# A change to a kernel

A Trainium2 kernel in raw Bass. Each change is traced through the code before it is run; then its result is given, and at the end why.

## The kernel

This version passes the check below. Parts that the changes do not touch are left out, as marked.

~~~python
from contextlib import ExitStack
import concourse.bass as bass
import numpy as np
from concourse import mybir
F32 = mybir.dt.float32
BF16 = mybir.dt.bfloat16
F32R = mybir.dt.float32r
I32 = mybir.dt.int32
ALU = mybir.AluOpType
ACT = mybir.ActivationFunctionType
AX_X = mybir.AxisListType.X
AX_XY = mybir.AxisListType.XY
P = 128
LN_EPS = 1e-5
DEN_EPS = 1e-6
C_IDENT = 0
C_CAUSAL = 128
C_HEAD8 = 256
C_BLOCK = 264
C_KEEP = 536
C_STRICT = 568
C_IOTA = 696
C_EYE7 = 712
C_TRASH = 904
C_WIDTH = 968
def constants(batch_tiles, tiles):
    c = np.zeros((P, C_WIDTH), np.float32)
    p = np.arange(P)[:, None]
# ... lines 29 to 40 left out
def at_least(eng, sem, count):
    if isinstance(count, int) and count <= 0:
        return
    eng.wait_ge(sem, count)
def pipeline(eng, tiles, depth, turn_tiles, step, loop=True):
    def peeled(its):
        for it in its:
            step(it, it % turn_tiles, it // turn_tiles, lambda lag, it=it: 0 <= it - lag < tiles)
    if not loop:
        peeled(range(tiles + depth))
        return
    peeled(range(turn_tiles))
    with eng.Fori(1, tiles // turn_tiles) as turn:
        for u in range(turn_tiles):
            step(turn_tiles * turn + u, u, turn, lambda lag: True)
    peeled(range(tiles, tiles + depth))
class Buffers:
    def __init__(self, nc, stack):
        self.nc, self.stack = nc, stack
    def sb(self, name, shape, dt=F32):
        return self.stack.enter_context(self.nc.sbuf_tensor(name, shape, dt))
    def ps(self, name, shape=(P, 512), dt=F32):
        return self.stack.enter_context(self.nc.psum_tensor(name, list(shape), dt))
    def sem(self, name):
        return self.stack.enter_context(self.nc.semaphore(name))
class Shared:
    def __init__(self, buffers):
        self.buffers, self.made = buffers, {}
    def sem(self, name):
        if name not in self.made:
            self.made[name] = self.buffers.sem(name)
        return self.made[name]
def linear_attention(nc, core, x_in, wqkT, wvT, woT, bqk, bv, bo, rwT, rb):
    x, xn_all, cst, NT = core.x, core.xn, core.cst, core.NT
    NH, DH = 16, 16
    KD = 2
    LX, LA, LB, LC, LD, LE = 0, 1, 2, 3, 4, 5
    GT, NG = core.GT, NT // core.GT
    DONE = (GT - 1 + LE) % GT
    with ExitStack() as stack:
        B = Buffers(nc, stack)
# ... lines 82 to 84 left out
        routing = Routing(core, B, "a_", 0)
# ... lines 86 to 111 left out
        xr = B.sb("a_xr", [P, 2, 256])
# ... lines 113 to 115 left out
        loaded = B.sem("a_loaded")
# ... lines 117 to 147 left out
        xr_kept = B.sem("a_xr_kept")
# ... lines 149 to 153 left out
        N_LOADS = 9
        with nc.Block() as block:
            @block.sync
            def _(sp):
                def tokens(b):
                    sp.dma_start(x[:, 8 * b:8 * b + 8, :],
                                 x_in[1024 * b:1024 * b + 1024, :].rearrange("(t p) d -> p t d", p=P)).then_inc(x_here, 16)
                tokens(0)
                sp.dma_start(cst[:, :], core.cst_dram).then_inc(loaded, 16)
                for dst, src in ((wqk, wqkT), (wv, wvT), (wo, woT), (rw, rwT)):
                    sp.dma_start(dst[:, :, :], src.rearrange("(k p) n -> p k n", p=P)).then_inc(loaded, 16)
                sp.dma_start(bias_qk[:, :], bqk.rearrange("(g p) -> p g", p=P), allow_slow_non_contiguous=True).then_inc(loaded, 16)
                for dst, src, width in ((bias_v, bv, 256), (bias_o, bo, 256), (bias_r, rb, 16)):
                    sp.dma_start(dst[:, :], src[None, :].to_broadcast([P, width])).then_inc(loaded, 16)
                sp.wait_ge(x_here, 16)
                for b in range(1, 4):
                    tokens(b)
                sp.wait_ge(zero_made, 1)
                slots = core.NE * core.CAP
                sp.dma_start(core.slots_dram[0:slots, :].rearrange("(p a b) d -> p a (b d)", p=P, b=10),
                             zero[:, :].unsqueeze(1).to_broadcast([P, slots // P // 10, 2560])).then_inc(core.zeroed, 16)
            @block.gpsimd
            def _(pool):
                pool.memset(zero[:, :], 0.0).then_inc(zero_made, 1)
                pool.memset(core.minus_half[:, :], -0.5).then_inc(made, 1)
                pool.memset(state[:, :, :], 0.0).then_inc(made, 1)
                pool.memset(vaug[:, :, :, :], 1.0).then_inc(made, 1)
                pool.wait_ge(made, 3)
                pool.wait_ge(loaded, 16 * N_LOADS)
                FROM = GT + DONE + 3
                def step(it, u, turn, live):
                    par = u % 2
                    if live(LX):
                        i = it
                        at_least(pool, ln_chain, 3 * i + 3)
                        pool.tensor_tensor(rstd[:, par:par + 1], mv[:, par, 1:2], core.minus_half[:, :], ALU.pow).then_inc(ln_rstd, 1)
                    if live(LA):
                        i = it - LA
                        q = (par + LA) % 2
                        at_least(pool, phi_ready, i + 1)
                        at_least(pool, s_psum, 4 * (i - 1))
                        for half in range(2):
                            ins = pool.tensor_tensor(
                                qbd[:, q, half, :, :],
                                phi[:, q, half:half + 1, :].to_broadcast([P, 8, P]),
                                cst[:, C_HEAD8:C_HEAD8 + 8].unsqueeze(2).to_broadcast([P, 8, P]), ALU.mult)
                        ins.then_inc(qbd_ready, 1)
                    if live(LC):
                        i = it - LC
                        q = (par + LC) % 2
                        at_least(pool, x_chain, 5 * i + 5)
                        pool.tensor_tensor(rstd2[:, q:q + 1], mv2[:, q, 1:2], core.minus_half[:, :], ALU.pow).then_inc(r_rstd, 1)
                    if live(LC):
                        i = it - LC
                        q = (par + LC) % 2
                        at_least(pool, xr_ready, i + 1)
                        pool.tensor_copy(xn_all[:, i, :], xr[:, q, :]).then_inc(xr_kept, 1)
                    k = it - FROM
                    if k >= 0:
                        if k == 0:
                            pool.wait_ge(core.zeroed, 16)
                        pool.wait_ge(xr_kept, k + 1)
                        routing.scatter(pool, k)
                pipeline(pool, NT, LE, GT, step, loop=False)
                for i in range(NT + LE - FROM, NT):
                    pool.wait_ge(xr_kept, i + 1)
                    routing.scatter(pool, i)
                routing.wait_scattered(pool)
            @block.scalar
            def _(act):
                act.wait_ge(loaded, 16 * N_LOADS)
                def step(it, u, turn, live):
                    par = u % 2
                    if live(LA):
                        i, q = it - LA, (par + LA) % 2
                        at_least(act, xlnT_psum, i + 1)
                        at_least(act, v_psum, i - 1)
                        act.activation(xlnT[:, q, :, :], b_t[:, 0:256].rearrange("p (k t) -> p k t", k=KD), ACT.Copy).then_inc(xlnT_ready, 1)
                    if live(LC):
                        i = it - LC
                        at_least(act, oT_psum, i + 1)
                        at_least(act, y_psum, i)
                        act.activation(oT[:, :, :], b_c[:, 0:256].rearrange("p (k t) -> p k t", k=KD), ACT.Copy).then_inc(oT_ready, 1)
                    if live(LA):
                        i, q = it - LA, (par + LA) % 2
                        at_least(act, qk_psum, i + 1)
                        at_least(act, phi_ready, i - 1)
                        for g in range(4):
                            act.activation(er[:, q, 0, g, :], b_qk[:, P * g:P * g + P], ACT.Exp, bias=bias_qk[:, g:g + 1])
                        for g in range(4):
                            ins = act.activation(er[:, q, 1, g, :], b_qk[:, P * g:P * g + P], ACT.Relu, bias=bias_qk[:, g:g + 1])
                        ins.then_inc(er_ready, 1)
                    if live(LD):
                        i = it - LD
                        at_least(act, xrT_psum, i + 1)
                        at_least(act, logits_psum, i)
                        act.activation(xrT[:, :, :], b_t[:, 256:512].rearrange("p (k t) -> p k t", k=KD), ACT.Copy).then_inc(xrT_ready, 1)
                    if live(LB):
                        i = it - LB
                        at_least(act, k_psum, i + 1)
                        at_least(act, st_psum, i)
                        act.activation(ktok[:, :], b_v[:, 256:512], ACT.Copy).then_inc(ktok_ready, 1)
                    if u == DONE + 2 and live(LE + GT + 1):
                        routing.exponentials(act, turn - 1)
                pipeline(act, NT, LE, GT, step)
                routing.exponentials(act, NG - 1)
            @block.tensor
            def _(pe):
                pe.wait_ge(loaded, 16 * N_LOADS)
                pe.wait_ge(made, 3)
                def scores(it, par, live, g):
                    if live(LB):
                        i, q, half = it - LB, (par + LB) % 2, g // 2
                        if g == 0:
                            at_least(pe, phi_ready, i + 1)
                            at_least(pe, qbd_ready, i + 1)
                        at_least(pe, s_ready, 4 * i + g - 1)
                        pe.matmul(b_s[g % 2][:, :], phi[:, q, 2 + half, :],
                                  qbd[:, q, half, 4 * (g % 2):4 * (g % 2) + 4, :],
                                  start=True, stop=True).then_inc(s_psum, 1)
# ... lines 274 to 373 left out
            def _(dve):
                dve.wait_ge(loaded, 16 * N_LOADS)
                dve.wait_ge(made, 3)
                routing.prepare(dve)
                def variance(src, st, m, chain, done):
                    dve.memset(tick[:, 0:1], 0.0)
                    dve.bn_stats(st, src).then_inc(chain, 1)
                    at_least(dve, chain, done + 1)
                    dve.memset(tick[:, 1:2], 0.0)
                    dve.bn_aggr(m, st).then_inc(chain, 1)
                    at_least(dve, chain, done + 2)
                    dve.tensor_scalar(m[:, 1:2], m[:, 1:2], LN_EPS, None, ALU.add).then_inc(chain, 1)
                def mask(it, live, g):
                    if live(LB):
                        i = it - LB
                        at_least(dve, s_psum, 4 * i + g + 1)
                        at_least(dve, o_psum, i)
                        dve.tensor_tensor(sc[:, 4 * g:4 * g + 4, :],
                                          b_s[g % 2][:, :].rearrange("p (h t) -> p h t", h=4),
                                          cst[:, C_CAUSAL:C_CAUSAL + P].unsqueeze(1).to_broadcast([P, 4, P]),
                                          ALU.mult).then_inc(s_ready, 1)
                counts = b_st[:, 288:512]
                def route(k, u, turn, live):
                    if u == DONE and k >= 4 and live(LE + GT - 1):
                        routing.vector(dve, turn - 1, routing.CHOOSE[k - 4])
                    if u == DONE + 1 and k < 4 and live(LE + GT):
                        routing.vector(dve, turn - 1, routing.CHOOSE[8 + k])
                    if u == DONE + 2 and k >= 4 and live(LE + GT + 1):
                        routing.vector(dve, turn - 1, routing.PLACE[k - 4])
                    if u == DONE + 3 and k < 10 and live(LE + GT + 2):
                        routing.vector(dve, turn - 1, routing.PLACE[8 + k])
                def step(it, u, turn, live):
# ... lines 406 to 458 left out
                    if live(LB):
                        i, q = it - LB, (par + LB) % 2
                        at_least(dve, o_psum, i + 1)
                        ops = b_o[:, 0:272].rearrange("p (h e) -> p h e", h=NH)
                        dve.tensor_scalar(den[:, :], ops[:, :, DH], DEN_EPS, None, ALU.max).then_inc(o_chain, 1)
                        at_least(dve, o_chain, 2 * i + 1)
                        dve.reciprocal(rec[:, :], den[:, :]).then_inc(o_chain, 1)
# ... lines 466 to 492 left out
class Routing:
    CHOOSE = range(1, 13)
    TAKE_COUNTS = range(13, 15)
    PLACE = range(15, 33)
    STEPS = 32
    def __init__(self, core, buffers, name, call):
        B, NT, NE, GT = buffers, core.NT, core.NE, core.GT
        self.core, self.first = core, NT // GT * call
# ... lines 501 to 510 left out
        self.which = B.sb(name + "r_which", [P, 2, GT])
# ... lines 512 to 515 left out
        self.gap = B.sb(name + "r_gap", [P, 2, GT])
        self.total = B.sb(name + "r_total", [P, GT])
        self.scatter_at = B.sb(name + "r_scatter_at", [P, 2, NT], I32)
        sem = core.shared.sem
        self.chain = sem("r_chain")
        self.chosen = sem("r_chosen")
        self.exp_ready = sem("r_exp_ready")
        self.counts_psum = sem("r_counts_psum")
        self.slots_ready = sem("r_slots_ready")
        self.scattered = sem("r_scattered")
    def prepare(self, dve):
        dve.tensor_copy(self.strict[:, :], self.core.cst[:, C_STRICT:C_STRICT + P])
        dve.memset(self.ones[:, :], 1.0)
        dve.memset(self.hot_pad[:, :], 0.0)
        dve.memset(self.base[:, :], 0.0)
    def vector(self, dve, g, n, at=None):
        core = self.core
        NE, GT, NT, CAP = core.NE, core.GT, core.NT, core.CAP
        SLOTS = NE * CAP
        wide = [P, GT, NE]
        tiles = bass.ds(g * GT, GT)
        iota = core.cst[:, C_IOTA:C_IOTA + NE].unsqueeze(1).to_broadcast(wide)
        trash = core.cst[:, C_TRASH:C_TRASH + 2 * NT].rearrange("p (r t) -> p r t", r=2)[:, :, tiles]
        key, eq, rest, hot, which, top = self.key, self.eq, self.rest, self.hot, self.which, self.top
        pos, kept, gate, gap, total, where = self.pos, self.kept, self.gate, self.gap, self.total, self.where
        if n > 1:
            dve.wait_ge(self.chain, self.STEPS * (g + self.first) + n - 1)
        if n <= 11:
            r, part = (0, n) if n <= 6 else (1, n - 6)
# ... lines 545 to 559 left out
        elif n == 13:
            dve.wait_ge(self.counts_psum, g + self.first + 1)
            ins = dve.tensor_tensor(key[:, :, :], at[:, 0:NE * GT].rearrange("p (t e) -> p t e", e=NE),
                                    self.base[:, :].unsqueeze(1).to_broadcast(wide), ALU.add)
# ... lines 564 to 579 left out
        elif n == 24:
            dve.tensor_scalar(self.scatter_at[:, :, tiles], where[:, :, :], float(SLOTS), None, ALU.add).then_inc(self.slots_ready, 1)
            ins = dve.scalar_tensor_tensor(core.gather_at[:, :, tiles], pos[:, :, :], float(SLOTS), kept[:, :, :], ALU.add, ALU.mult)
        elif n == 25:
            dve.wait_ge(self.exp_ready, g + self.first + 1)
            ins = dve.tensor_scalar(total[:, :], gap[:, 1, :], 1.0, None, ALU.add)
        elif n == 26:
# ... lines 587 to 600 left out
        if n == 12:
            dve.wait_ge(self.chain, self.STEPS * (g + self.first) + n)
            dve.tensor_tensor(gap[:, 0, :], top[:, 1, :], top[:, 0, :], ALU.subtract).then_inc(self.chosen, 1)
    def exponentials(self, act, g):
        act.wait_ge(self.chosen, g + self.first + 1)
        act.activation(self.gap[:, 1, :], self.gap[:, 0, :], ACT.Exp).then_inc(self.exp_ready, 1)
    def count(self, pe, g, at):
        NE, GT = self.core.NE, self.core.GT
        width = NE * (GT + 1)
        pe.wait_ge(self.chosen, g + self.first + 1)
        pe.matmul(at[:, 0:width], self.strict[:, :], self.hot_pad[:, NE * GT:NE * GT + width], start=True, stop=False)
        for back in range(1, GT + 1):
            ins = pe.matmul(at[:, 0:width], self.ones[:, :], self.hot_pad[:, NE * (GT - back):NE * (GT - back) + width],
                            start=False, stop=(back == GT))
        ins.then_inc(self.counts_psum, 1)
    def wait_counts_taken(self, pe, g):
        pe.wait_ge(self.chain, self.STEPS * (g + self.first) + 14)
    def scatter(self, pool, i):
        core = self.core
        pool.wait_ge(self.slots_ready, i // core.GT + self.first + 1)
        for r in range(2):
            pool.indirect_dma_start(
                out=core.slots_dram[:, :], out_offset=bass.IndirectOffsetOnAxis(ap=self.scatter_at[:, r, i:i + 1], axis=0),
                in_=core.xn[:, i, :], in_offset=None).then_inc(self.scattered, 16)
    def wait_scattered(self, pool):
        core = self.core
        pool.wait_ge(self.scattered, 16 * 2 * core.GT * (self.first + core.NT // core.GT))
def experts(nc, core, w1, b1, w2, b2, name, call):
    NE, CAP = core.NE, core.CAP
    D, F = w1.shape[1], w1.shape[2]
    KD, KF, TS = D // P, F // P, CAP // P
    HALF = CAP // 2
    LT, LM = 0, 1
    BEFORE = NE * call
    with ExitStack() as stack:
        B = Buffers(nc, stack)
        w1b = B.sb(name + "e_w1", [P, KD, F])
        w1_high = B.sb(name + "e_w1_high", [P, KD, F], F32R)
        w1_low = B.sb(name + "e_w1_low", [P, KD, F], F32R)
        w2b = B.sb(name + "e_w2", [P, KF, D])
        w2_high = B.sb(name + "e_w2_high", [P, KF, D], F32R)
        w2_low = B.sb(name + "e_w2_low", [P, KF, D], F32R)
        b1b = B.sb(name + "e_b1", [P, 2, KF])
        b2b = B.sb(name + "e_b2", [P, 2, D])
        tok = B.sb(name + "e_tok", [P, 2, TS, D])
        tokT_high = B.sb(name + "e_tokT_high", [P, 2, KD, CAP], F32R)
        tokT_low = B.sb(name + "e_tokT_low", [P, 2, KD, CAP], F32R)
        RING = 4
        h = B.sb(name + "e_h", [P, RING, CAP])
        hT_high = B.sb(name + "e_hT_high", [P, KF, CAP], F32R)
        hT_low = B.sb(name + "e_hT_low", [P, KF, CAP], F32R)
        y = B.sb(name + "e_y", [P, 2, TS, D])
        psum, bank = core.psum, core.bank
        w1_loaded = core.shared.sem("e_w1_loaded")
        w2_loaded = core.shared.sem("e_w2_loaded")
        b2_loaded = [core.shared.sem(f"e_b2_loaded{u}") for u in range(2)]
        tok_loaded = [core.shared.sem(f"e_tok_loaded{u}") for u in range(2)]
        w1_halved = core.shared.sem("e_w1_halved")
        w1_split = core.shared.sem("e_w1_split")
        w2_halved = core.shared.sem("e_w2_halved")
        w2_split = core.shared.sem("e_w2_split")
# ... lines 662 to 672 left out
        T_AFTER = [1, 3, 5]
        T_GROUPS = [(6, [(0, 0, 4)]), (7, [(1, 0, 4)]), (6, [(0, 4, TS - 4), (1, 4, TS - 4)])]
        def turns(eng, depth, step):
            first = 4
            for it in range(first):
                step(it, it % 2, it // 2, lambda lag, it=it: 0 <= it - lag < NE)
            with eng.Fori(first // 2, NE // 2) as turn:
                for u in range(2):
                    step(2 * turn + u, u, turn, lambda lag: True)
            for it in range(NE, NE + depth):
                step(it, it % 2, it // 2, lambda lag, it=it: 0 <= it - lag < NE)
        with nc.Block() as block:
            @block.sync
            def _(sp):
                def step(it, u, turn, live):
                    if live(0):
                        e, g = it, it + BEFORE
                        at_least(sp, tokT_psum, 3 * (g - 1))
                        sp.dma_start(tok[:, u, :, :], core.slots_dram[bass.ds(e * CAP, CAP), :].rearrange("(p t) d -> p t d", t=TS)).then_inc(tok_loaded[u], 16)
                        at_least(sp, w1_split, g)
                        sp.dma_start(w1b[:, :, :], w1[bass.ds(e, 1), :, :].rearrange("o (k p) f -> p (o k) f", p=P)).then_inc(w1_loaded, 16)
                        sp.dma_start(b1b[:, u, :], b1[bass.ds(e, 1), :, :].rearrange("o p c -> (o p) c")).then_inc(w1_loaded, 16)
                        at_least(sp, y_ready, TS * (g - 1))
                        sp.dma_start(b2b[:, u, :], b2[bass.ds(e, 1), :].to_broadcast([P, D])).then_inc(b2_loaded[u], 16)
                        at_least(sp, w2_split, g)
                        sp.dma_start(w2b[:, :, :], w2[bass.ds(e, 1), :, :].rearrange("o (c p) d -> p (o c) d", p=P)).then_inc(w2_loaded, 16)
                    if live(2):
                        e, g = it - 2, it - 2 + BEFORE
                        at_least(sp, y_ready, TS * (g + 1))
                        sp.dma_start(core.expert_out[bass.ds(e * CAP, CAP), :].rearrange("(p t) d -> p t d", t=TS), y[:, u, :, :]).then_inc(y_stored[u], 16)
                turns(sp, 2, step)
                for u in range(2):
                    sp.wait_ge(y_stored[u], 16 * (NE // 2) * (call + 1))
            @block.gpsimd
            def _(pool):
                def step(it, u, turn, live):
                    e, g = it, it + BEFORE
                    pool.wait_ge(w1_halved, g + 1)
                    pool.tensor_tensor(w1_low[:, :, :], w1b[:, :, :], w1_high[:, :, :].bitcast(F32), ALU.subtract).then_inc(w1_split, 1)
                    pool.wait_ge(w2_halved, g + 1)
                    pool.tensor_tensor(w2_low[:, :, :], w2b[:, :, :], w2_high[:, :, :].bitcast(F32), ALU.subtract).then_inc(w2_split, 1)
                turns(pool, 0, step)
            @block.tensor
            def _(pe):
                def transposes(g, u, turn, n):
                    b, runs = T_GROUPS[n]
                    if n == 0:
                        pe.wait_ge(tok_loaded[u], 16 * ((turn + BEFORE // 2) + 1))
                    at_least(pe, tokT_ready, 3 * g + n - 1 if n != 1 else 3 * g - 1)
                    at = 0
                    for k, t0, m in runs:
                        for t in range(t0, t0 + m):
                            ins = pe.transpose(bank[b][:, at:at + P], tok[:, u, t, P * k:P * k + P], ident)
                            at += P
                    ins.then_inc(tokT_psum, 1)
                def step(it, u, turn, live):
                    if not live(LM):
                        for n in range(3):
                            transposes(it + BEFORE, u, turn, n)
                        return
                    e, g, v = it - LM, it - LM + BEFORE, 1 - u
                    pe.wait_ge(w1_split, g + 1)
                    pe.wait_ge(tokT_ready, 3 * (g + 1))
                    for c in range(KF):
                        at_least(pe, h_made, KF * g + c - 1)
                        f = slice(P * c, P * c + P)
                        for half in range(2):
                            s = slice(HALF * half, HALF * half + HALF)
                            for k in range(KD):
                                out = bank[2 * (c % 2) + half][:, 0:HALF]
                                high, low = w1_high[:, k, f], w1_low[:, k, f]
                                pe.matmul(out, high, tokT_high[:, v, k, s], start=(k == 0), stop=False)
                                pe.matmul(out, high, tokT_low[:, v, k, s], start=False, stop=False)
                                ins = pe.matmul(out, low, tokT_high[:, v, k, s], start=False, stop=(k == KD - 1))
                        ins.then_inc(h_psum, 1)
                        if live(LT) and c in T_AFTER:
                            transposes(it + BEFORE, u, turn, T_AFTER.index(c))
                    pe.wait_ge(w2_split, g + 1)
                    def product(t, chunks):
                        s = slice(P * t, P * t + P)
                        for c in chunks:
                            if t == 0 or c == KF - 1:
                                pe.wait_ge(h_split, KF * g + c + 1)
                            out = bank[4 + t % 2][:, 0:D]
                            high, low = hT_high[:, c, s], hT_low[:, c, s]
                            pe.matmul(out, high, w2_high[:, c, :], start=(c == 0), stop=False)
                            pe.matmul(out, high, w2_low[:, c, :], start=False, stop=False)
                            ins = pe.matmul(out, low, w2_high[:, c, :], start=False, stop=(c == KF - 1))
                        return ins
                    at_least(pe, y_ready, TS * g)
                    for t in range(2):
                        product(t, range(KF - 1))
                    for t in range(2):
                        product(t, [KF - 1]).then_inc(y_psum, 1)
                    for t in range(2, TS):
                        at_least(pe, y_ready, TS * g + t - 1)
                        product(t, range(KF)).then_inc(y_psum, 1)
                turns(pe, 1, step)
            @block.scalar
            def _(act):
                def step(it, u, turn, live):
                    if live(LM):
                        e, g, v = it - LM, it - LM + BEFORE, 1 - u
                        act.wait_ge(w2_loaded, 16 * (g + 1))
                        at_least(act, y_psum, TS * g)
                        act.activation(w2_high[:, :, :], w2b[:, :, :], ACT.Copy).then_inc(w2_halved, 1)
                        for c in range(KF + 1):
                            if c < KF:
                                act.wait_ge(h_psum, KF * g + c + 1)
                                at_least(act, h_split, KF * g + c - RING + 1)
                                act.activation(h[:, c % RING, :].rearrange("p (a b) -> p a b", a=2), psum[:, 2 * (c % 2):2 * (c % 2) + 2, 0:HALF],
                                               ACT.Gelu, bias=b1b[:, v, c:c + 1]).then_inc(h_made, 1)
                            if c >= 1:
                                act.wait_ge(h_made, KF * g + c)
                                act.activation(hT_high[:, c - 1, :], h[:, (c - 1) % RING, :], ACT.Copy).then_inc(h_high, 1)
                    if live(0):
                        e, g = it, it + BEFORE
                        act.wait_ge(w1_loaded, 32 * (g + 1))
                        at_least(act, h_psum, KF * g)
                        act.activation(w1_high[:, :, :], w1b[:, :, :], ACT.Copy).then_inc(w1_halved, 1)
                turns(act, 1, step)
            @block.vector
            def _(dve):
                def transposed(g, u, n):
                    b, runs = T_GROUPS[n]
                    dve.wait_ge(tokT_psum, 3 * g + n + 1)
                    k0, t0, m = runs[0]
                    if len(runs) == 1:
                        at, src = (slice(None), u, k0, slice(P * t0, P * (t0 + m))), bank[b][:, 0:P * m]
                    else:
                        at = (slice(None), u, slice(None), slice(P * t0, P * (t0 + m)))
                        src = bank[b][:, 0:KD * P * m].rearrange("p (k s) -> p k s", k=KD)
                    dve.tensor_copy(tokT_high[at], src).then_inc(tokT_chain, 1)
                    dve.wait_ge(tokT_chain, 3 * g + n + 1)
                    dve.tensor_tensor(tokT_low[at], src, tokT_high[at].bitcast(F32), ALU.subtract).then_inc(tokT_ready, 1)
                def step(it, u, turn, live):
                    if not live(LM):
                        for n in range(3):
                            transposed(it + BEFORE, u, n)
                    else:
                        e, g = it - LM, it - LM + BEFORE
                        for c in range(KF):
                            dve.wait_ge(h_high, KF * g + c + 1)
                            dve.tensor_tensor(hT_low[:, c, :], h[:, c % RING, :], hT_high[:, c, :].bitcast(F32), ALU.subtract).then_inc(h_split, 1)
                            if live(LT) and c in T_AFTER:
                                transposed(it + BEFORE, u, T_AFTER.index(c))
                    if live(LM):
                        e, g, v = it - LM, it - LM + BEFORE, 1 - u
                        before = turn - 1 if u == 0 else turn
                        at_least(dve, y_stored[v], 16 * (before + BEFORE // 2))
                        dve.wait_ge(b2_loaded[v], 16 * (before + 1 + BEFORE // 2))
                        for t in range(TS):
                            dve.wait_ge(y_psum, TS * g + t + 1)
                            dve.tensor_tensor(y[:, v, t, :], bank[4 + t % 2][:, 0:D], b2b[:, v, :], ALU.add).then_inc(y_ready, 1)
                turns(dve, 1, step)
class Gathered:
    RING = 4
    def __init__(self, core, buffers, name, call):
        self.core, self.turns, self.tiles = core, core.NT // self.RING * call, core.NT * call
        self.rows = buffers.sb(name + "g_rows", [P, self.RING, 2, 256])
        self.fetched = [core.shared.sem(f"g_fetched{u}") for u in range(self.RING)]
        self.added = core.shared.sem("g_added")
    def gather(self, pool, i):
        core, R = self.core, self.RING
        if i >= R:
            pool.wait_ge(self.added, 2 * (i - R + 1 + self.tiles))
        for r in range(2):
            pool.indirect_dma_start(
                out=self.rows[:, i % R, r, :], out_offset=None, in_=core.expert_out[:, :],
                in_offset=bass.IndirectOffsetOnAxis(ap=core.gather_at[:, r, i:i + 1], axis=0)).then_inc(self.fetched[i % R], 16)
    def add(self, dve, turn, u, i):
        x = self.core.x
        dve.wait_ge(self.fetched[u], 32 * (turn + 1 + self.turns))
        for r in range(2):
            dve.scalar_tensor_tensor(x[:, i, :], self.rows[:, u, r, :], self.core.weight[:, r, bass.ds(i, 1)], x[:, i, :],
                                     ALU.mult, ALU.add).then_inc(self.added, 1)
            dve.wait_ge(self.added, 2 * (i + self.tiles) + r + 1)
def combine(nc, core, out):
    NT, x, R = core.NT, core.x, Gathered.RING
    with ExitStack() as stack:
        B = Buffers(nc, stack)
        rows_in = Gathered(core, B, "c_", 1)
        stored = B.sem("c_stored")
        with nc.Block() as block:
            @block.gpsimd
            def _(pool):
                for i in range(NT):
                    rows_in.gather(pool, i)
            @block.vector
            def _(dve):
                with dve.Fori(0, NT // R) as turn:
                    for u in range(R):
                        rows_in.add(dve, turn, u, R * turn + u)
            @block.sync
            def _(sp):
                with sp.Fori(0, NT // R) as turn:
                    sp.wait_ge(rows_in.added, 2 * (R * (turn + 1) + rows_in.tiles))
                    sp.dma_start(out[bass.ds(turn * R * P, R * P), :].rearrange("(t p) d -> p t d", p=P),
                                 x[:, bass.ds(turn * R, R), :]).then_inc(stored, 16)
                sp.wait_ge(stored, 16 * (NT // R))
def nystrom_attention(nc, core, wqkT, wvT, woT, bqk, bv, bo, rwT, rb):
    x, xn_all, cst, NT = core.x, core.xn, core.cst, core.NT
    KD, BT = 2, 8
    NB = NT // BT
    PR = 8
    ITERS = 6
    SIM1, SIM2, SIM3 = 1.0 / 64, 1.0 / 1024, 1.0 / 64
    with ExitStack() as stack:
        B = Buffers(nc, stack)
# ... lines 882 to 929 left out
        xr = B.sb("n_xr", [P, 2, 256])
        xrT = B.sb("n_xrT", [P, KD, P])
        psum, bank = core.psum, core.bank
        routing = Routing(core, B, "n_", 1)
# ... lines 934 to 940 left out
        S = {name: B.sem("n_" + name) for name in names}
        ident = cst[:, C_IDENT:C_IDENT + P]
        eye = [cst[:, C_EYE7 + 64 * n:C_EYE7 + 64 * n + 64].unsqueeze(1).to_broadcast([P, 4, 64]) for n in range(3)]
        TOP, LOW = slice(0, 64), slice(64, P)
        X_PER, Y_PER = 1 + 3 * ITERS - 1, 1 + ITERS
        def x_count(b, n, what):
            return X_PER * b + (1 if n < 0 else 1 + 3 * n + what + 1)
        def y_count(b, n):
            return Y_PER * b + n + 2
        def first(b):
            return isinstance(b, int) and b == 0
        SLOTS = 2 * (BT - 1) + 7
        def stages(slot, project, b):
            for lag, stage in ((2, "normalise"), (3, "transpose"), (5, "v"), (4, "qk"), (0, "add"), (1, "stats"), (6, "sums")):
                t, odd = divmod(slot - lag, 2)
                if not odd and 0 <= t < BT:
                    project(b, t, stage)
        def batches(eng, project, pairs, inverse, rows, loop=True):
            def tail(b, step):
                if not first(b + 1):
                    rows(b, BT + step)
            def body(b, more):
                pairs(b, "open")
                tail(b - 1, 0)
                if eng is nc.tensor:
                    pairs(b, "landmarks")
                    pairs(b, 0)
                    tail(b - 1, 1)
                else:
                    tail(b - 1, 1)
                    pairs(b, 0)
                    pairs(b, "landmarks")
                pairs(b, 1)
                tail(b - 1, 2)
                for step in range(2, PR):
                    pairs(b, step)
                if more:
                    stages(0, project, b + 1)
                pairs(b, PR)
                if more:
                    stages(1, project, b + 1)
                pairs(b, "close")
                if more:
                    stages(2, project, b + 1)
                pairs(b, PR + 1)
                for slot in range(3 * ITERS + 1):
                    for group in range(2):
                        inverse(b, (slot + 2) // 3 - 1, (slot + 2) % 3, group)
                    if more:
                        stages(slot + 3, project, b + 1)
                for step in range(BT):
                    rows(b, step)
            for slot in range(SLOTS):
                stages(slot, project, 0)
            body(0, True)
            if loop:
                with eng.Fori(1, NB - 1) as b:
                    body(b, True)
            else:
                for b in range(1, NB - 1):
                    body(b, True)
            body(NB - 1, False)
            for step in range(3):
                tail(NB - 1, step)
        with nc.Block() as block:
            @block.sync
            def _(sp):
                for dst, src in ((wqk, wqkT), (wv, wvT), (wo, woT), (rw, rwT)):
                    sp.dma_start(dst[:, :, :], src.rearrange("(k p) n -> p k n", p=P)).then_inc(S["loaded"], 16)
                sp.dma_start(bias_qk[:, :], bqk.rearrange("(g p) -> p g", p=P), allow_slow_non_contiguous=True).then_inc(S["loaded"], 16)
                sp.dma_start(bias_v[:, :], bv[None, :].to_broadcast([P, 256])).then_inc(S["loaded"], 16)
                sp.dma_start(bias_o[:, :], bo[None, :].to_broadcast([P, 256])).then_inc(S["loaded"], 16)
                sp.dma_start(bias_r[:, :], rb[None, :].to_broadcast([P, 16])).then_inc(S["loaded"], 16)
            @block.gpsimd
            def _(pool):
                AHEAD = 2
                pool.memset(p_blk[:, :, :], 0.0).then_inc(S["made"], 1)
                pool.memset(q3_blk[:, :, :], 0.0).then_inc(S["made"], 1)
                pool.memset(z_blk[:, :, :], 0.0).then_inc(S["made"], 1)
                pool.wait_ge(S["made"], 3)
                pool.memset(z_blk[TOP, :, 16:17], 1.0).then_inc(S["made"], 1)
                pool.memset(z_blk[LOW, :, 33:34], 1.0).then_inc(S["made"], 1)
                def project(b, t, stage):
                    if stage == "stats":
                        pool.wait_ge(S["ln_chain"], 3 * (BT * b + t) + 3)
                        pool.tensor_tensor(rstd[:, :], mv[:, 1:2], core.minus_half[:, :], ALU.pow).then_inc(S["rstd_ready"], 1)
                        if BT * b + t + AHEAD < NT:
                            rows_in.gather(pool, BT * b + t + AHEAD)
                def pairs(b, step):
                    if step == 2:
                        pool.wait_ge(S["sums_ready"], 2 * BT * b + 2 * BT)
                        at_least(pool, S["s1_psum"], 2 * BT * b)
                        for k in range(KD):
                            ins = pool.tensor_tensor(k_blk[:, k, :, :], k_sum[:, k:k + 1, :].to_broadcast([P, 8, 64]),
                                                     cst[:, C_HEAD8:C_HEAD8 + 8].unsqueeze(2).to_broadcast([P, 8, 64]), ALU.mult)
                        ins.then_inc(S["k_blk_ready"], 1)
                        pool.tensor_copy(qT[:, :, :], q_next[:, :, :]).then_inc(S["q_moved"], 1)
                def inverse(b, n, what, group):
                    tile, odd = divmod(3 * (n + 1) + what - 3, 2)
                    if group == 1 and not odd and 0 <= tile < BT and b > 0:
                        send(BT * (b - 1) + tile)
                def rows(b, step):
                    if 0 <= step - 2 < BT:
                        i = BT * b + step - 2
                        pool.wait_ge(S["x_chain"], 5 * i + 5)
                        pool.tensor_tensor(rstd2[:, :], mv2[:, 1:2], core.minus_half[:, :], ALU.pow).then_inc(S["r_rstd"], 1)
                        pool.wait_ge(S["xr_ready"], i + 1)
                        pool.tensor_copy(xn_all[:, i, :], xr[:, step % 2, :]).then_inc(S["xr_kept"], 1)
                def send(i):
                    pool.wait_ge(S["xr_kept"], i + 1)
                    routing.scatter(pool, i)
                for i in range(AHEAD):
                    rows_in.gather(pool, i)
                batches(pool, project, pairs, inverse, rows, loop=False)
                for i in range(NT - BT, NT):
                    send(i)
                routing.wait_scattered(pool)
            @block.scalar
            def _(act):
                act.wait_ge(S["loaded"], 16 * 8)
                act.wait_ge(S["made"], 5)
                def project(b, t, stage):
                    i = BT * b + t
                    if stage == "transpose":
                        act.wait_ge(S["xlnT_psum"], i + 1)
                        at_least(act, S["v_psum"], i - 1)
# ... lines 1067 to 1118 left out
                    def exponentials(half):
                        if step < BT:
                            act.wait_ge(S["s1_shifted"], 2 * (BT * b + step) + half + 1)
                            at_least(act, S["e1T_psum"], 2 * (BT * b + max(step - 1, 0)))
                            act.activation(e1[:, step % 2, 8 * half:8 * half + 8, :], s1[:, half, :, :], ACT.Exp, scale=SIM1).then_inc(S["e1_ready"], 1)
# ... lines 1124 to 1143 left out
            def _(pe):
                pe.wait_ge(S["loaded"], 16 * 8)
                pe.wait_ge(S["made"], 5)
                def project(b, t, stage):
# ... lines 1148 to 1298 left out
                def row_logits(i):
                    pe.wait_ge(S["xrT_ready"], i + 1)
                    for k in range(KD):
                        ins = pe.matmul(bank[6][:, 256:272], xrT[:, k, :], rw[:, k, :], start=(k == 0), stop=(k == KD - 1))
                    ins.then_inc(S["logits_psum"], 1)
# ... lines 1304 to 1306 left out
            def _(dve):
                dve.wait_ge(S["loaded"], 16 * 8)
                dve.wait_ge(S["made"], 5)
                routing.prepare(dve)
                def variance(src, st, m, chain, done):
                    dve.memset(tick[:, 0:1], 0.0)
                    dve.bn_stats(st, src).then_inc(chain, 1)
                    at_least(dve, chain, done + 1)
                    dve.memset(tick[:, 1:2], 0.0)
                    dve.bn_aggr(m, st).then_inc(chain, 1)
                    at_least(dve, chain, done + 2)
                    dve.tensor_scalar(m[:, 1:2], m[:, 1:2], LN_EPS, None, ALU.add).then_inc(chain, 1)
                def project(b, t, stage):
                    i, u = BT * b + t, t % 2
# ... lines 1321 to 1342 left out
                ROUTE = {2: range(1, 5), 3: range(5, 9), 4: range(9, 13), 6: range(13, 19), 7: range(19, 25),
                         8: range(25, 29), PR + 1: range(29, 33)}
                def pairs(b, step):
# ... lines 1346 to 1380 left out
                    if step < PR:
# ... lines 1382 to 1385 left out
                        at_least(dve, S["e3_ready"], PR * b)
                        dve.tensor_scalar(neg3[:, step:step + 1], max3[:, step:step + 1], -SIM3, None, ALU.mult).then_inc(S["neg3_ready"], 1)
                    if 1 <= step <= PR:
                        n, u = PR * b + step - 1, (step - 1) % 2
# ... lines 1390 to 1418 left out
                def rows(b, step):
# ... lines 1420 to 1451 left out
                    if 0 <= step - 2 < BT:
# ... lines 1453 to 1455 left out
                        at_least(dve, S["xr_kept"], BT * b + max(step - 3, 0))
                        dve.tensor_scalar(xr[:, u, :], x[:, i, :], mv2[:, 0:1], rstd2[:, :], ALU.subtract, ALU.mult).then_inc(S["xr_ready"], 1)
                    if 0 <= step - 3 < BT:
                        i = BT * b + step - 3
# ... lines 1460 to 1467 left out
def build_program(nc, a, out):
    with ExitStack() as stack:
        B = Buffers(nc, stack)
        core = Core()
        core.NT, core.NE, core.CAP, core.GT = 32, 16, 640, 8
        slots, spare = core.NE * core.CAP, 2 * core.NT * P
        core.x = B.sb("x_tokens", [P, core.NT, 256])
        core.cst = B.sb("const", [P, C_WIDTH])
        core.cst_dram = a["const"]
        core.minus_half = B.sb("minus_half", [P, 1])
        core.gather_at = B.sb("gather_at", [P, 2, core.NT], I32)
        core.weight = B.sb("gate_weight", [P, 2, core.NT])
        core.psum = B.ps("psum", [P, 8, 512])
        core.bank = [core.psum[:, i, :] for i in range(8)]
        core.slots_dram = nc.dram_tensor("slots_dram", [slots + spare, 256], F32, kind="Internal").ap()
        core.expert_out = nc.dram_tensor("expert_out", [slots, 256], F32, kind="Internal").ap()
        core.zeroed = B.sem("zeroed")
        core.shared = Shared(B)
        with ExitStack() as tokens:
            core.xn = Buffers(nc, tokens).sb("xn_tokens_a", [P, core.NT, 256])
            linear_attention(nc, core, a["x"], a["a_wqkT"], a["a_wvT"], a["a_woT"], a["a_bqk"], a["a_bv"], a["a_bo"],
                             a["rwT"], a["rb"])
        experts(nc, core, a["w1"], a["b1"], a["w2"], a["b2"], "f_", 0)
        with ExitStack() as tokens:
            core.xn = Buffers(nc, tokens).sb("xn_tokens_b", [P, core.NT, 256])
            nystrom_attention(nc, core, a["n_wqk"], a["n_wv"], a["n_wo"], a["n_bqk"], a["n_bv"], a["n_bo"],
                              a["rwT"], a["rb"])
        experts(nc, core, a["w1"], a["b1"], a["w2"], a["b2"], "g_", 1)
        combine(nc, core, out)
def kernel(**inputs):
    import concourse.bacc as _bacc
    from concourse.bass_utils import run_bass_kernel_spmd as _run
    z = {k.removeprefix("L0_"): np.asarray(v) for k, v in inputs.items()}
    wqkv, bqkv = z["attn_b_Wqkv"], z["attn_b_bqkv"]
# ... lines 1502 to 1525 left out
    aps = {k: nc.dram_tensor("in_" + k, v.shape, mybir.dt.from_np(v.dtype), kind="ExternalInput").ap() for k, v in arrays.items()}
    out = nc.dram_tensor("out", [4096, 256], F32, kind="ExternalOutput").ap()
# ... lines 1528 to 1531 left out
~~~

## The check

Each version is built for the chip and then run in the instruction-level simulator with its race detector on. The run must end, and the outputs must be finite and agree with the reference within bounds. A version can fail by a data race, a semaphore race, a deadlock, NaN or inf, wrong values, a read of memory that it has not written, or a refusal by the build. The simulator fills memory that was never written with NaN and refuses most reads of bytes that still belong to an earlier tile. The race detector takes semaphore waits and drains, with what follows from them, as order. Queue order serves between TensorE's matmuls and transposes, except in the row-tile case below; on another engine it does not order a compute instruction's write after an earlier compute instruction's read, whatever the distance. It also counts as data races, when nothing orders them, two engines on one PSUM bank and 32-partition quadrant, reads included; two matmuls from different row tiles of one tiling mode into one bank and quadrant; and two Pool instructions in which different Q7 cores both read or both write the same 16 partitions, the cores being counted from each operand's start partition. A wait on an engine's compute instruction covers its earlier compute instructions. Most reads of SBUF or PSUM bytes last written under another tensor's name are refused, padding included.

## Change 1, to the kernel above

~~~diff
--- before.py
+++ after.py
@@ -168,6 +168,8 @@
                 sp.wait_ge(x_here, 16)
                 for b in range(1, 4):
                     tokens(b)
+                load_w1(sp, core, *core.first_layer, 0, 0)
+                load_w2(sp, core, core.second_layer, 0)
                 sp.wait_ge(zero_made, 1)
                 slots = core.NE * core.CAP
                 sp.dma_start(core.slots_dram[0:slots, :].rearrange("(p a b) d -> p a (b d)", p=P, b=10),
@@ -218,7 +220,7 @@
                 for i in range(NT + LE - FROM, NT):
                     pool.wait_ge(xr_kept, i + 1)
                     routing.scatter(pool, i)
-                routing.wait_scattered(pool)
+                routing.wait_scattered(pool, NT)
             @block.scalar
             def _(act):
                 act.wait_ge(loaded, 16 * N_LOADS)
@@ -621,10 +623,16 @@
         for r in range(2):
             pool.indirect_dma_start(
                 out=core.slots_dram[:, :], out_offset=bass.IndirectOffsetOnAxis(ap=self.scatter_at[:, r, i:i + 1], axis=0),
-                in_=core.xn[:, i, :], in_offset=None).then_inc(self.scattered, 16)
-    def wait_scattered(self, pool):
-        core = self.core
-        pool.wait_ge(self.scattered, 16 * 2 * core.GT * (self.first + core.NT // core.GT))
+                in_=core.xn[:, i % core.xn.shape[1], :], in_offset=None).then_inc(self.scattered, 16)
+    def wait_scattered(self, pool, tiles):
+        pool.wait_ge(self.scattered, 16 * 2 * (self.core.GT * self.first + tiles))
+def load_w1(sp, core, w1, b1, e, u):
+    loaded = core.shared.sem("e_w1_loaded")
+    sp.dma_start(core.w1b[:, :, :], w1[bass.ds(e, 1), :, :].rearrange("o (k p) f -> p (o k) f", p=P)).then_inc(loaded, 16)
+    sp.dma_start(core.b1b[:, u, :], b1[bass.ds(e, 1), :, :].rearrange("o p c -> (o p) c")).then_inc(loaded, 16)
+def load_w2(sp, core, w2, e):
+    loaded = core.shared.sem("e_w2_loaded")
+    sp.dma_start(core.w2b[:, :, :], w2[bass.ds(e, 1), :, :].rearrange("o (c p) d -> p (o c) d", p=P)).then_inc(loaded, 16)
 def experts(nc, core, w1, b1, w2, b2, name, call):
     NE, CAP = core.NE, core.CAP
     D, F = w1.shape[1], w1.shape[2]
@@ -634,13 +642,11 @@
     BEFORE = NE * call
     with ExitStack() as stack:
         B = Buffers(nc, stack)
-        w1b = B.sb(name + "e_w1", [P, KD, F])
+        w1b, w2b, b1b = core.w1b, core.w2b, core.b1b
         w1_high = B.sb(name + "e_w1_high", [P, KD, F], F32R)
         w1_low = B.sb(name + "e_w1_low", [P, KD, F], F32R)
-        w2b = B.sb(name + "e_w2", [P, KF, D])
         w2_high = B.sb(name + "e_w2_high", [P, KF, D], F32R)
         w2_low = B.sb(name + "e_w2_low", [P, KF, D], F32R)
-        b1b = B.sb(name + "e_b1", [P, 2, KF])
         b2b = B.sb(name + "e_b2", [P, 2, D])
         tok = B.sb(name + "e_tok", [P, 2, TS, D])
         tokT_high = B.sb(name + "e_tokT_high", [P, 2, KD, CAP], F32R)
@@ -689,13 +695,14 @@
                         e, g = it, it + BEFORE
                         at_least(sp, tokT_psum, 3 * (g - 1))
                         sp.dma_start(tok[:, u, :, :], core.slots_dram[bass.ds(e * CAP, CAP), :].rearrange("(p t) d -> p t d", t=TS)).then_inc(tok_loaded[u], 16)
-                        at_least(sp, w1_split, g)
-                        sp.dma_start(w1b[:, :, :], w1[bass.ds(e, 1), :, :].rearrange("o (k p) f -> p (o k) f", p=P)).then_inc(w1_loaded, 16)
-                        sp.dma_start(b1b[:, u, :], b1[bass.ds(e, 1), :, :].rearrange("o p c -> (o p) c")).then_inc(w1_loaded, 16)
+                        if not (isinstance(it, int) and it == 0):
+                            at_least(sp, w1_split, g)
+                            load_w1(sp, core, w1, b1, e, u)
                         at_least(sp, y_ready, TS * (g - 1))
                         sp.dma_start(b2b[:, u, :], b2[bass.ds(e, 1), :].to_broadcast([P, D])).then_inc(b2_loaded[u], 16)
-                        at_least(sp, w2_split, g)
-                        sp.dma_start(w2b[:, :, :], w2[bass.ds(e, 1), :, :].rearrange("o (c p) d -> p (o c) d", p=P)).then_inc(w2_loaded, 16)
+                        if not (isinstance(it, int) and it == 0):
+                            at_least(sp, w2_split, g)
+                            load_w2(sp, core, w2, e)
                     if live(2):
                         e, g = it - 2, it - 2 + BEFORE
                         at_least(sp, y_ready, TS * (g + 1))
@@ -1011,6 +1018,8 @@
                 sp.dma_start(bias_v[:, :], bv[None, :].to_broadcast([P, 256])).then_inc(S["loaded"], 16)
                 sp.dma_start(bias_o[:, :], bo[None, :].to_broadcast([P, 256])).then_inc(S["loaded"], 16)
                 sp.dma_start(bias_r[:, :], rb[None, :].to_broadcast([P, 16])).then_inc(S["loaded"], 16)
+                load_w1(sp, core, *core.first_layer, 0, 0)
+                load_w2(sp, core, core.second_layer, 0)
             @block.gpsimd
             def _(pool):
                 AHEAD = 2
@@ -1045,7 +1054,9 @@
                         pool.wait_ge(S["x_chain"], 5 * i + 5)
                         pool.tensor_tensor(rstd2[:, :], mv2[:, 1:2], core.minus_half[:, :], ALU.pow).then_inc(S["r_rstd"], 1)
                         pool.wait_ge(S["xr_ready"], i + 1)
-                        pool.tensor_copy(xn_all[:, i, :], xr[:, step % 2, :]).then_inc(S["xr_kept"], 1)
+                        if i >= 2 * BT:
+                            routing.wait_scattered(pool, i - 2 * BT + 1)
+                        pool.tensor_copy(xn_all[:, i % (2 * BT), :], xr[:, step % 2, :]).then_inc(S["xr_kept"], 1)
                 def send(i):
                     pool.wait_ge(S["xr_kept"], i + 1)
                     routing.scatter(pool, i)
@@ -1054,7 +1065,7 @@
                 batches(pool, project, pairs, inverse, rows, loop=False)
                 for i in range(NT - BT, NT):
                     send(i)
-                routing.wait_scattered(pool)
+                routing.wait_scattered(pool, NT)
             @block.scalar
             def _(act):
                 act.wait_ge(S["loaded"], 16 * 8)
@@ -1482,6 +1493,11 @@
         core.slots_dram = nc.dram_tensor("slots_dram", [slots + spare, 256], F32, kind="Internal").ap()
         core.expert_out = nc.dram_tensor("expert_out", [slots, 256], F32, kind="Internal").ap()
         core.zeroed = B.sem("zeroed")
+        core.first_layer, core.second_layer = (a["w1"], a["b1"]), a["w2"]
+        _, D, F = a["w1"].shape
+        core.w1b = B.sb("expert_w1", [P, D // P, F])
+        core.w2b = B.sb("expert_w2", [P, F // P, D])
+        core.b1b = B.sb("expert_b1", [P, 2, F // P])
         core.shared = Shared(B)
         with ExitStack() as tokens:
             core.xn = Buffers(nc, tokens).sb("xn_tokens_a", [P, core.NT, 256])
@@ -1489,7 +1505,7 @@
                              a["rwT"], a["rb"])
         experts(nc, core, a["w1"], a["b1"], a["w2"], a["b2"], "f_", 0)
         with ExitStack() as tokens:
-            core.xn = Buffers(nc, tokens).sb("xn_tokens_b", [P, core.NT, 256])
+            core.xn = Buffers(nc, tokens).sb("xn_tokens_b", [P, 2 * core.GT, 256])
             nystrom_attention(nc, core, a["n_wqk"], a["n_wv"], a["n_wo"], a["n_bqk"], a["n_bv"], a["n_bo"],
                               a["rwT"], a["rb"])
         experts(nc, core, a["w1"], a["b1"], a["w2"], a["b2"], "g_", 1)
~~~

### Trace

1. Hunks in order.
 - `linear_attention` SP: adds `load_w1` and `load_w2` for expert 0 before `wait_ge(zero_made, 1)`. Touches `core.w1b`, `core.b1b[:, 0]`, `core.w2b`, `e_w1_loaded`, `e_w2_loaded`.
 - `linear_attention` Pool: `wait_scattered(pool, NT)`.
 - `scatter` reads `core.xn[:, i % core.xn.shape[1], :]`; `wait_scattered` takes a tile count.
 - New `load_w1` and `load_w2`.
 - `experts`: `w1b`, `w2b`, `b1b` come from `core`; the SP loads of these are skipped at `it == 0`.
 - `nystrom_attention` SP: the same two prefetches after its own loads.
 - `nystrom_attention` Pool `rows`: for `i >= 16` a wait on `scattered`, then a copy into slot `i % 16`; the final wait takes `NT`.
 - `build_program`: three persistent tensors; `xn_tokens_b` shrinks from 32 tiles to 16.

2. Are the names available at the first prefetch? `core.first_layer`, `core.second_layer` and the three tensors are set before `core.shared = Shared(B)`, and all of that precedes the call of `linear_attention`. `load_w1(sp, core, *core.first_layer, 0, 0)` expands to w1, b1, e = 0, u = 0, matching the signature. `Shared.sem` allocates from the outer `Buffers`, so the semaphore outlives the attention's stack. The names resolve.

3. Do the load counts agree with the waits? In call 0 the attention adds 16 + 16 to `e_w1_loaded`, and ACT waits `32 * (g + 1)` = 32 at g = 0. At it = 1 SP first waits `w1_split` >= 1, then loads, reaching 64 for g = 1. A middle trip, it = 7, waits for 7 splits and brings the total to 256 for g = 7. After call 0 the total is 512. The nystrom prefetch makes 544, and call 1's g = 16 needs 32 * 17 = 544. `e_w2_loaded` goes to 16, 32, ..., 256, then 272 against 16 * 17. Each wait asks for everything issued up to then, because the next load is gated by the split. Inside `Fori` `it` is not an int, so the skip happens only in the peeled trip 0. The counts close.

4. Can the nystrom prefetch overwrite weights still being read? The gate `at_least(sp, w1_split, 16)` is gone for it = 0 of call 1. The last readers of `w1b`, `w2b` and `b1b` are instructions of call 0's block, which has ended before the nystrom block opens. At its end SP waits `y_stored[u]` for all sixteen experts, and each store needed `y_ready`, hence `y_psum`, hence `h_made` and both splits of the last expert. SP itself therefore has that order. The line `sp.wait_ge(y_stored[u], 16 * (NE // 2) * (call + 1))` closes this.

5. Space. F is not printed in full, so the attention's total cannot be formed. In the experts the three tensors only move. In nystrom, 16 tiles of 256 fp32 (16 KiB per partition) are given back against the same three tensors. In `linear_attention` the growth is their whole size; its total rests on omitted declarations.

6. Order of the nystrom `scattered` counts. `self.first` is 32 // 8 * 1 = 4, so `core.GT * self.first` = 32 tiles of call 0, which contributed 32 * 32 = 1024 increments. For tile i the wait is `32 * (32 + i - 15)`: i = 16 gives 1056, i = 22 gives 1248, i = 31 gives 1536. Numerically this is the completion of tiles 0 to i - 16, which is the tile that last used slot `i % 16`. The number matches the intent.

7. Could that wait hang? Pool's order in body b, with `loop=False`, is: tails for tiles 8b-2 and 8b-1, then in `inverse` the sends 8(b-1) to 8(b-1)+7, then `rows(b, 2..7)` for tiles 8b to 8b+5. For i = 16 (b = 2, step 2) tile 0 was sent in body 1. For i = 22 (tail in body 3) tile 6 was sent in body 1. For i = 31 (tail after body 3) tile 15 was sent in body 2. The needed scatters are always issued earlier, so there is no deadlock.

8. Does the count identify the scatter it is meant for? The question is how many scatters are outstanding at i = 16. Body 1 sends tiles 0 to 7, body 2's `inverse` sends tiles 8 to 15, all before `rows(2, 2)`. Sixteen tiles times two DMAs, 32 DMAs, each `.then_inc(self.scattered, 16)`, have been issued on the one semaphore, with nothing in the printed Pool code waiting on `scattered` between them. The wait asks for 1056, only 32 increments beyond call 0's, out of 512 that may arrive.

9. What orders those increments? The Trainium skill's DMA page states that a DMA's sixteen increments come from SDMA engines that finish independently, and that with two DMAs in flight on one semaphore a wait for the first's count can pass on increments of the second; it asks for one semaphore per in-flight slot. The scatters are SWDGE DMAs on Pool's queue, and the same page says one queue does not order completions across engines. So 1056, taken by itself, could be met by, say, engine 0's increments for 32 DMAs.

10. Is there another order between tile 0's scatter and the overwrite? The following `pool.tensor_copy(xn_all[:, i % (2 * BT), :], xr[:, step % 2, :])` at i = 16 writes slot 0, which `in_=core.xn[:, 0, :]` of tile 0 reads. `xr_kept`, `slots_ready`, `x_chain` and `xr_ready` are all signals that precede a scatter or belong to another tile; none is raised by a scatter's end. Issuing from Pool does not by itself show a scatter's end. Of the signals named here only `scattered` is raised by a scatter's end, and the wait on it is a partial one. At i = 22 the issued scatters are still tiles 0 to 15 while seven are demanded; at i = 24 tiles 0 to 23 are issued and nine are demanded. The partial wait repeats.

11. Contrast with the remaining waits. `wait_scattered(pool, NT)` at each end asks for all increments issued: 1024 after call 0 and 2048 after call 1. Those are exact. The old code had only such full waits on `scattered`; `fetched`, `tok_loaded` and `y_stored` are split by slot. The new wait is the first partial one on this semaphore.

12. Weighing. The prefetch, the counts and the ring arithmetic hold. The likely fault is the partial wait, which starts at nystrom tile 16: different DMAs' increments may meet it, on the printed program order. Its consequence would be an unordered read and write of an `xn_tokens_b` slot, but the wait comes before the copy, so the semaphore race would be met first. A data race report is the next likeliest; wrong values would need late DMA reads. A pass would require the checker to take one queue's DMA completions as ordered. Forecast: a semaphore race.

Verdict before the run: it fails with a semaphore race (chance of passing: 14 in 100).

### Result

The version failed with a semaphore race.

~~~text
SemaphoreRace: Pool (I-7130) waits for semaphore $106 r_scattered >= 1440, which can be met by Pool (I-6965) (incremented it to 1424), Pool (I-6968) (incremented it to 1440) and also by Pool (I-7102) (incremented it to 1776), Pool (I-7105) (incremented it to 1792): on hardware the wait may pass after either.
~~~

## Trying a fix

Step 8 found the partial wait, and step 10 its recurrence. `r_scattered` >= 1440 is the wait at nystrom tile 28: 1424 and 1440 are tile 12's two scatters, while 1776 and 1792 are tile 23's, already issued. Alternate groups need separate counters, each awaited in full.

~~~diff
--- before.py
+++ after.py
@@ -525,5 +525,5 @@
         self.counts_psum = sem("r_counts_psum")
         self.slots_ready = sem("r_slots_ready")
-        self.scattered = sem("r_scattered")
+        self.scattered = [sem(f"r_scattered{u}") for u in range(2)]
     def prepare(self, dve):
         dve.tensor_copy(self.strict[:, :], self.core.cst[:, C_STRICT:C_STRICT + P])
@@ -624,7 +624,11 @@
             pool.indirect_dma_start(
                 out=core.slots_dram[:, :], out_offset=bass.IndirectOffsetOnAxis(ap=self.scatter_at[:, r, i:i + 1], axis=0),
-                in_=core.xn[:, i % core.xn.shape[1], :], in_offset=None).then_inc(self.scattered, 16)
+                in_=core.xn[:, i % core.xn.shape[1], :], in_offset=None).then_inc(self.scattered[i // core.GT % 2], 16)
+    def wait_group(self, pool, g):
+        pool.wait_ge(self.scattered[g % 2], 16 * 2 * self.core.GT * ((self.first + g) // 2 + 1))
     def wait_scattered(self, pool, tiles):
-        pool.wait_ge(self.scattered, 16 * 2 * (self.core.GT * self.first + tiles))
+        groups = tiles // self.core.GT
+        for g in range(groups - 2, groups):
+            self.wait_group(pool, g)
 def load_w1(sp, core, w1, b1, e, u):
     loaded = core.shared.sem("e_w1_loaded")
@@ -1055,6 +1059,6 @@
                         pool.tensor_tensor(rstd2[:, :], mv2[:, 1:2], core.minus_half[:, :], ALU.pow).then_inc(S["r_rstd"], 1)
                         pool.wait_ge(S["xr_ready"], i + 1)
-                        if i >= 2 * BT:
-                            routing.wait_scattered(pool, i - 2 * BT + 1)
+                        if i >= 2 * BT and i % BT == 0:
+                            routing.wait_group(pool, i // BT - 2)
                         pool.tensor_copy(xn_all[:, i % (2 * BT), :], xr[:, step % 2, :]).then_inc(S["xr_kept"], 1)
                 def send(i):
~~~

Tile 16 waits for 768 on the first counter, everything issued there, because tiles 16 to 23 are sent only in body 3. Tile 24 does the same on the second. The final waits ask for 512 each in call 0 and 1024 each in call 1. No wait precedes its senders. One semaphore more is needed, and a later fault may have been hidden, but the counts close and a pass is likely. Chance of passing: 88 in 100.

The patched version passed the check.

The pass confirms that the two-semaphore counts are accepted and that the whole changed kernel, the prefetch and the 16-tile ring included, meets the check; it was not run on a chip. The patch cures the fault. It waits for more than the one tile that last used the slot: tile 16's copy now waits for the scatters of tiles 0 to 7, and tile 24's for those of tiles 8 to 15.

## Why change 1 failed

The rule comes from the Trainium skill's DMA page: while several DMAs that share a semaphore are in flight, a partial count does not say which of them has landed. An increment left uncounted is safe if it is ordered after the wait or after the increments that the wait counted. Before the change each tile had its own slot in `xn_tokens_b` and `scattered` was awaited only in full.

A chip can be harmed: the wait could pass early and `pool.tensor_copy` overwrite a row of `core.xn` that a scatter still reads (not run).

The trace in hindsight. Steps 8 to 10 decided it: scatters outstanding on one semaphore and a partial count. Recounted, the ring's waits of 1056, 1248 and 1536 and the load counts of 544 and 272 hold.

Step 12 expected the report at nystrom tile 16, whose wait asks for 1056; the message names a later tile's wait. The mechanism is the same.

Step 5 left the space total open because declarations are omitted. The failing version was built and reached the race check, so that doubt is settled. Its message says nothing about the prefetch of steps 3 and 4; the patched version keeps the prefetch and passed.

To carry over. When a change shrinks a buffer to a ring and guards its reuse by a DMA completion count, list every DMA already issued on that semaphore at the wait. Where nothing else orders those DMAs, a count below their full total need not show that the DMA it is meant for has landed; the patched version alternates semaphores by group and waits for the full count.
